# A change to a kernel

A Trainium2 kernel in raw Bass. Each change is traced through the code before it is run; then its result is given, and at the end why.

## The inputs

The reference program's inputs, by name, type and shape:

~~~text
x: float32 [30000, 512]
src: int32 [30000]
dst: int32 [30000]
L0_gnn_W1: float32 [512, 512]
L0_gnn_b1: float32 [512]
L0_gnn_gamma1: float32 [512]
L0_gnn_beta1: float32 [512]
L0_gnn_W2: float32 [512, 512]
L0_gnn_b2: float32 [512]
L0_gnn_gamma2: float32 [512]
L0_gnn_beta2: float32 [512]
L1_gnn_W: float32 [512, 512]
L1_gnn_b: float32 [512]
~~~

## The kernel

This version passes the check below. Parts that the changes do not touch are left out, as marked.

~~~python
from contextlib import ExitStack
import concourse.bass as bass
from concourse import mybir
P = 128
ALU = mybir.AluOpType
ACT = mybir.ActivationFunctionType
F32 = mybir.dt.float32
F32R = mybir.dt.float32r
BF16 = mybir.dt.bfloat16
I32 = mybir.dt.int32
EPS = 1e-5
SLOTS = 3
NORM_SLOTS = 6
CHUNKS = 2
WINDOW = CHUNKS * P
NOWHERE = 1 << 16
class Tile:
    def __init__(self, i, u, slots):
        self.i, self.u, self.slots = i, u, slots
    @property
    def n(self):
        return self.i * self.slots + self.u
    def after(self, k):
        return Tile(self.i + (self.u + k) // self.slots, (self.u + k) % self.slots, self.slots)
def run_tiles(engine, count, slots, body):
    rounds = (count - 1) // slots
    last = rounds - 1 if rounds > 2 else 1
    for n in range(slots):
        body(Tile(0, n, slots), n)
    if last > 1:
        with engine.Fori(1, last) as i:
            for u in range(slots):
                body(Tile(i, u, slots), None)
    for n in range(last * slots, count):
        body(Tile(n // slots, n % slots, slots), n)
def gnn_kernel(nc, x, src, dst, W1, b1, g1, be1, W2, b2, g2, be2, W3, b3, out, force_general=False):
    N, D = x.shape
    E = src.shape[0]
    NT = -(-N // P)
    NP = NT * P
    LAST = N - (NT - 1) * P
    NC = -(-E // P)
    EL = E - (NC - 1) * P
    KD = D // P
    THALF = [(h, min(P, NT - h * P)) for h in range(-(-NT // P))]
    CHALF = [(h, min(P, NC - h * P)) for h in range(-(-NC // P))]
    TRASH = NP + P
    ROWS = NP + 2 * P
    assert D == 512 and NT <= 2 * P and NC <= 2 * P and NT > 3 * SLOTS
    with ExitStack() as ctx:
        def sb(name, shape, dt=F32):
            return ctx.enter_context(nc.sbuf_tensor(name, shape, dt))
        def sem(name):
            return ctx.enter_context(nc.semaphore(name))
        def scratch(name, shape, dt=F32):
            return nc.dram_tensor(name, shape, dt, kind="Internal").ap()
        H = [scratch(f"H{q}", (2 * ROWS, D)) for q in range(3)]
        X2 = scratch("X2", (NP, D))
        SRC = scratch("src_padded", (E + 2 * WINDOW, 1), I32)
        DST = scratch("dst_padded", (E + 2 * WINDOW, 1), I32)
        ident = sb("ident", [P, P])
        ones = sb("ones", [P, P])
        before = sb("before", [P, P])
        after = sb("after", [P, P])
        col_i = sb("col_i", [P, 2 * P], I32)
        row_i = sb("row_i", [P, 1], I32)
        col = sb("col", [P, 2 * P])
        colb = sb("colb", [P, 2 * P], BF16)
        row = sb("row", [P, 2])
        neg_half = sb("neg_half", [P, 2 * P])
        dinv = sb("dinv", [P, NT])
        dinv2 = sb("dinv2", [P, NT])
        edge_to = sb("edge_to", [P, CHUNKS, NT])
        edge_from = sb("edge_from", [P, CHUNKS, NT], I32)
        rstd_x = sb("rstd_x", [P, NT])
        nb_x = sb("nb_x", [P, NT])
        general = sb("general", [P, 1], I32)
        Whi = [sb(f"Whi{q}", [P, KD, D], F32R) for q in range(3)]
        Wlo = [sb(f"Wlo{q}", [P, KD, D], F32R) for q in range(3)]
        vecs = [sb(f"vec{k}", [P, D]) for k in range(7)]
        bias_b, gamma_b, beta_b = vecs[0:3], vecs[3:5], vecs[5:7]
        Self = [sb(f"self{u}", [P, D]) for u in range(SLOTS)]
        G = [sb(f"g{u}", [P, CHUNKS, D]) for u in range(SLOTS)]
        S = [sb(f"s{u}", [P, CHUNKS, P]) for u in range(SLOTS)]
        Ahi = [sb(f"ahi{u}", [P, D], F32R) for u in range(SLOTS)]
        Alo = [sb(f"alo{u}", [P, D], F32R) for u in range(SLOTS)]
        Cv = [sb(f"conv{u}", [P, D]) for u in range(SLOTS)]
        Y = [sb(f"y{u}", [P, D]) for u in range(SLOTS)]
        Xt = [sb(f"x{u}", [P, D]) for u in range(SLOTS)]
        R = [sb(f"r{u}", [P, D]) for u in range(SLOTS)]
        X2t = [sb(f"x2{u}", [P, D]) for u in range(SLOTS)]
        Ho = [sb(f"ho{u}", [P, D]) for u in range(SLOTS)]
        small = [sb(f"small{u}", [P, 32]) for u in range(NORM_SLOTS)]
        idx = [sb(f"idx{u}", [P, CHUNKS], I32) for u in range(SLOTS)]
        bank = [ctx.enter_context(nc.psum_tensor(f"bank{b}", [P, 512], F32)) for b in range(8)]
        Agg, Out = bank[0:SLOTS], bank[SLOTS:2 * SLOTS]
        step = sem("prep_step")
        done = [0]
        def then(ins):
            done[0] += 1
            ins.then_inc(step, 1)
            return done[0]
        ints = sb("ints", [P, 2, WINDOW], I32)
        ints2 = sb("ints2", [P, 2, WINDOW], I32)
        fl = sb("fl", [P, 2, WINDOW])
        fl2 = sb("fl2", [P, 2, WINDOW])
        lo_t = sb("lo_t", [P, NC])
        hi_t = sb("hi_t", [P, NC])
        deg = sb("deg", [P, NT])
        oh_lo = [sb(f"oh_lo{u}", [P, P], BF16) for u in range(4)]
        oh_hi = [sb(f"oh_hi{u}", [P, 2 * P], BF16) for u in range(4)]
        cnt = sb("cnt", [P, 2])
        start_i = sb("start_i", [P, 2], I32)
        seen = sb("seen", [P, 2])
        ok = sb("ok", [P, 2])
        pad_i = sb("pad_i", [2, WINDOW], I32)
        loaded = sem("edges_loaded")
        weights = sem("weights_loaded")
        padded = sem("edges_padded")
        pads = sem("pads_written")
        consts = sem("consts_made")
        cols = sem("columns_made")
        dve1 = sem("dve_step")
        w_split = sem("weights_split")
        w_free = sem("weights_staged_free")
# ... lines 126 to 128 left out
        counted = sem("degrees_counted")
        windows = sem("windows_fetched")
        stage = [Self[0], Self[1], Self[2], Xt[0]]
        with nc.Block() as block:
            @block.sync
            def _(sp):
                sp.wait_ge(consts, 1)
                for h, rows in CHALF:
                    full = rows if h < len(CHALF) - 1 or EL == P else rows - 1
                    sp.dma_start(ints[0:full, h, 0:P],
                                 dst[h * P * P:(h * P + full) * P].rearrange("(c j) -> c j", j=P)).then_inc(loaded, 16)
                    if full < rows:
                        sp.dma_start(ints[full:rows, h, 0:EL],
                                     dst[(NC - 1) * P:E].rearrange("(a j) -> a j", a=1)).then_inc(loaded, 16)
                for a, b in ((src, SRC), (dst, DST)):
                    r = next(k for k in (16, 15, 12, 10, 8, 6, 5, 4, 3, 2, 1) if E % k == 0)
                    sp.dma_start(b[0:E, :].rearrange("(a j) o -> a (j o)", a=r),
                                 a.rearrange("(a j) -> a j", a=r)).then_inc(padded, 16)
                sp.wait_ge(pads, 1)
                sp.dma_start(SRC[E:E + 2 * WINDOW, :].rearrange("(a j) o -> a (j o)", a=2), pad_i[:, :])\
                    .then_inc(padded, 16)
                sp.wait_ge(padded, 48)
                sp.wait_ge(pads, 2)
                sp.dma_start(DST[E:E + 2 * WINDOW, :].rearrange("(a j) o -> a (j o)", a=2), pad_i[:, :])\
                    .then_inc(padded, 16)
                for k, v in enumerate((b1, b2, b3, g1, g2, be1, be2)):
                    sp.dma_start(vecs[k][:, :], v.rearrange("(a d) -> a d", a=1).broadcast_to([P, D]))\
                        .then_inc(weights, 16)
                for q, w in enumerate((W1, W2, W3)):
                    wv = w.rearrange("(k p) n -> k p n", p=P)
                    if q:
                        sp.wait_ge(w_free, 4 * q)
                    for k in range(KD):
                        sp.dma_start(stage[k][:, :], wv[k, :, :]).then_inc(weights, 16)
                sp.wait_ge(weights, 16 * (7 + 3 * KD))
                sp.wait_ge(padded, 64)
            @block.gpsimd
            def _(pool):
                nc.gpsimd.memset(ints[:, :, :], -1).then_inc(consts, 1)
                nc.gpsimd.iota(col_i[:, :], pattern=[[1, 2 * P]], base=0, channel_multiplier=0).then_inc(cols, 1)
                nc.gpsimd.iota(row_i[:, :], pattern=[[0, 1]], base=0, channel_multiplier=1).then_inc(cols, 1)
                nc.gpsimd.memset(pad_i[:, :], 0).then_inc(pads, 1)
                pool.wait_ge(padded, 48)
                nc.gpsimd.memset(pad_i[:, :], NP).then_inc(pads, 1)
                pool.wait_ge(counted, 2)
                nc.gpsimd.tensor_tensor(dinv[:, :], dinv2[:, :], neg_half[:, 0:NT], ALU.pow).then_inc(counted, 1)
                pool.wait_ge(counted, 5)
                pool.wait_ge(padded, 64)
                for h, rows in THALF:
                    for a, o in ((SRC, ints2), (DST, ints)):
                        pool.indirect_dma_start(
                            o[0:rows, h, :], None, a,
                            bass.IndirectOffsetOnAxis(ap=start_i[0:rows, h:h + 1], axis=0),
                            bounds_check=E, oob_is_err=False).then_inc(windows, 16)
            @block.scalar
            def _(act):
                for q in range(3):
                    for k in range(KD):
                        act.wait_ge(weights, 16 * (7 + KD * (q + 1)))
                        nc.scalar.activation(Whi[q][:, k, :], stage[k][:, :], ACT.Copy).then_inc(w_split, 1)
            @block.vector
            def _(dve):
                n = [0]
                def link(ins):
                    n[0] += 1
                    ins.then_inc(dve1, 1)
                    dve.wait_ge(dve1, n[0])
# ... lines 196 to 206 left out
                link(nc.vector.tensor_scalar(after[:, :], col[:, 0:P], row[:, 0:1], None, ALU.is_lt))
                dve.wait_ge(loaded, 16 * (len(CHALF) + (EL < P)))
                nc.vector.tensor_scalar(ints2[:, :, 0:P], ints[:, :, 0:P], 7, None, ALU.arith_shift_right)
                link(nc.vector.tensor_scalar(ints2[:, :, P:2 * P], ints[:, :, 0:P], P - 1, None, ALU.bitwise_and))
# ... lines 211 to 214 left out
                def one_hot(t, known):
                    if known is None or known >= 4:
                        dve.wait_ge(hot_used, t.n - 3)
                    nc.vector.tensor_scalar(oh_lo[t.u][:, :], colb[:, 0:P], lo_t[:, bass.ds(t.n, 1)], None,
                                            ALU.is_equal).then_inc(hot_made, 1)
                    nc.vector.tensor_scalar(oh_hi[t.u][:, 0:NT], colb[:, 0:NT], hi_t[:, bass.ds(t.n, 1)], None,
                                            ALU.is_equal).then_inc(hot_made, 1)
                run_tiles(dve, NC, 4, one_hot)
                dve.wait_ge(counted, 1)
                nc.vector.tensor_copy(deg[:, :], bank[2][:, 0:NT])
                nc.vector.tensor_scalar(dinv2[:, :], bank[2][:, 0:NT], 1.0, None, ALU.add).then_inc(counted, 1)
                dve.wait_ge(counted, 3)
                link(nc.vector.memset(cnt[:, :], 0.0))
                dve.wait_ge(turned, 3)
                for h, rows in THALF:
                    c = nc.vector.tensor_copy(cnt[0:rows, h:h + 1], bank[3][0:rows, h:h + 1])
                c.then_inc(turned, 1)
                dve.wait_ge(counted, 4)
                nc.vector.tensor_copy(start_i[:, 0:len(THALF)], bank[4][:, 0:len(THALF)]).then_inc(counted, 1)
                dve.wait_ge(windows, 32 * len(THALF))
                link(nc.vector.memset(seen[:, :], 0.0))
                for h, rows in THALF:
# ... lines 237 to 268 left out
                                                        ALU.add, ALU.mult))
                    link(nc.vector.tensor_scalar(fl2[r, h, :], fl2[r, h, :], float(NOWHERE), None, ALU.add))
                nc.vector.tensor_copy(ok[:, 0:1], ok[:, 1:2]).then_inc(turned, 1)
                dve.wait_ge(turned, 10)
                for k in range(CHUNKS):
                    c = nc.vector.tensor_copy(edge_from[:, k, :], bank[6 + k][:, 0:NT])
                for q in range(3):
                    for k in range(KD):
                        dve.wait_ge(w_split, KD * q + k + 1)
                        nc.vector.tensor_tensor(Wlo[q][:, k, :], stage[k][:, :], Whi[q][:, k, :].bitcast(F32),
                                                ALU.subtract).then_inc(w_free, 1)
            @block.tensor
            def _(pe):
                pe.wait_ge(turned, 1)
                pe.wait_ge(dve1, 5)
                for h, rows in CHALF:
                    nc.tensor.transpose(bank[0][:, h * P:h * P + rows], fl[0:rows, h, 0:P], ident[0:rows, 0:rows])
                    m = nc.tensor.transpose(bank[1][:, h * P:h * P + rows], fl[0:rows, h, P:2 * P],
                                            ident[0:rows, 0:rows])
                m.then_inc(turned, 1)
                def count(t, known):
                    pe.wait_ge(hot_made, 2 * t.n + 2)
                    m = nc.tensor.matmul(bank[2][:, 0:NT], oh_lo[t.u][:, :], oh_hi[t.u][:, 0:NT],
                                         start=(known == 0), stop=(known == NC - 1), skip_group_check=True)
                    m.then_inc(hot_used, 1)
                    if known == NC - 1:
                        pe.wait_ge(hot_used, NC)
                        nc.tensor.transpose(bank[7][0:P, 0:P], ident[:, :], ident[:, :]).then_inc(counted, 1)
                run_tiles(pe, NC, 4, count)
                pe.wait_ge(counted, 2)
                for h, rows in THALF:
                    m = nc.tensor.matmul(bank[3][0:rows, h:h + 1], deg[:, h * P:h * P + rows], ones[:, 0:1],
                                         start=True, stop=True, skip_group_check=True)
                m.then_inc(turned, 1)
                pe.wait_ge(turned, 4)
                for h, _ in THALF:
                    m = nc.tensor.matmul(bank[4][:, h:h + 1], before[:, :], cnt[:, h:h + 1], start=True, stop=(h == 0),
                                         skip_group_check=True)
                    if h:
                        m = nc.tensor.matmul(bank[4][:, h:h + 1], ones[:, :], cnt[:, 0:1], start=False, stop=True,
                                             skip_group_check=True)
                m.then_inc(counted, 1)
                pe.wait_ge(turned, 5)
                nc.tensor.matmul(bank[5][:, 0:1], ones[:, :], ok[:, 0:1], start=True, stop=True).then_inc(turned, 1)
                for after_step in (7, 9):
                    pe.wait_ge(turned, after_step)
                    for k in range(CHUNKS):
                        for h, rows in THALF:
                            m = nc.tensor.transpose(bank[6 + k][:, h * P:h * P + rows],
                                                    fl2[0:rows, h, k * P:(k + 1) * P], ident[0:rows, 0:rows])
                    m.then_inc(turned, 1)
# ... lines 320 to 323 left out
        NX = [*Self, *Xt]
        NH = [*Cv, *Y]
        def rows_of(known):
            return LAST if known == NT - 1 else P
        with nc.Block() as block:
            @block.sync
            def _(sp):
                def load(t, known):
                    r = rows_of(known)
                    if known is None or known >= NORM_SLOTS:
                        sp.wait_ge(hn_made, t.n - NORM_SLOTS + 1)
                    sp.dma_start(NX[t.u][0:r, :], x[bass.ds(t.n * P, r), :]).then_inc(x_in[t.u], 16)
                run_tiles(sp, NT, NORM_SLOTS, load)
                for u in range(NORM_SLOTS):
                    sp.wait_ge(x_in[u], 16 * len(range(u, NT, NORM_SLOTS)))
            @block.vector
            def _(dve):
                def keep(t):
                    m = small[t.u]
                    nc.vector.tensor_copy(rstd_x[:, bass.ds(t.n, 1)], m[:, 9:10])
                    nc.vector.scalar_tensor_tensor(nb_x[:, bass.ds(t.n, 1)], m[:, 6:7], -1.0, m[:, 9:10],
                                                   ALU.mult, ALU.mult)
                def coefs(t):
                    m = small[t.u]
                    nc.vector.tensor_tensor(m[:, 10:11], m[:, 9:10], dinv[:, bass.ds(t.n, 1)], ALU.mult)\
                        .then_inc(sc_made, 1)
                    dve.wait_ge(sc_made, t.n + 1)
                    nc.vector.scalar_tensor_tensor(m[:, 11:12], m[:, 6:7], -1.0, m[:, 10:11], ALU.mult, ALU.mult)\
                        .then_inc(co_made, 1)
                def stats(t, known):
                    m = small[t.u]
                    dve.wait_ge(x_in[t.u], 16 * (t.i + 1))
                    if known is None or known >= NORM_SLOTS:
                        dve.wait_ge(hn_made, t.n - NORM_SLOTS + 1)
                    nc.vector.bn_stats(m[:, 0:6], NX[t.u][:, :]).then_inc(st_made, 1)
                    if known != 0:
                        dve.wait_ge(rs_made, t.n)
                        dve.wait_ge(st_made, t.n + 1)
                        keep(t.after(-1))
                    else:
                        dve.wait_ge(st_made, 1)
                    nc.vector.bn_aggr(m[:, 6:8], m[:, 0:6]).then_inc(ag_made, 1)
                    if known != 0:
                        coefs(t.after(-1))
                    dve.wait_ge(ag_made, t.n + 1)
                    nc.vector.tensor_scalar(m[:, 8:9], m[:, 7:8], EPS, None, ALU.add).then_inc(ve_made, 1)
                    if known == NT - 1:
                        dve.wait_ge(rs_made, NT)
                        keep(t)
                        coefs(t)
                run_tiles(dve, NT, NORM_SLOTS, stats)
            @block.gpsimd
            def _(pool):
                def power(t, known):
                    m = small[t.u]
                    pool.wait_ge(ve_made, t.n + 1)
                    nc.gpsimd.tensor_tensor(m[:, 9:10], m[:, 8:9], neg_half[:, 0:1], ALU.pow).then_inc(rs_made, 1)
                run_tiles(pool, NT, NORM_SLOTS, power)
            @block.scalar
            def _(act):
                def store(t, known):
                    r = rows_of(known)
                    act.wait_ge(hn_made, t.n + 1)
                    act.dma_start(H[0][bass.ds(t.n * P, r), :], NH[t.u][0:r, :]).then_inc(h_out[t.u], 16)
                def normalise(t, known):
                    m = small[t.u]
                    act.wait_ge(co_made, t.n + 1)
                    if known is None or known >= NORM_SLOTS:
                        act.wait_ge(h_out[t.u], 16 * t.i)
                    nc.scalar.activation(NH[t.u][:, :], NX[t.u][:, :], ACT.Relu, bias=m[:, 11:12],
                                         scale=m[:, 10:11]).then_inc(hn_made, 1)
                    if known != 0:
                        store(t.after(-1), None)
                    if known == NT - 1:
                        store(t, known)
                run_tiles(act, NT, NORM_SLOTS, normalise)
                for u in range(NORM_SLOTS):
                    act.wait_ge(h_out[u], 16 * len(range(u, NT, NORM_SLOTS)))
# ... lines 402 to 404 left out
        def general_sums(q):
            def k(c):
                return q * NC + c
# ... lines 408 to 416 left out
                def fetch(c):
                    sp.dma_start(ints2[:, 0, 0:1], SRC[bass.ds(c * P, P), :]).then_inc(g_idx, 16)
                    sp.dma_start(ints2[:, 0, 1:2], DST[bass.ds(c * P, P), :]).then_inc(g_idx, 16)
                    sp.dma_start(row_i32, DST[bass.ds(c * P, P), :].rearrange("j o -> o j").broadcast_to([P, P]))\
                        .then_inc(g_idx, 16)
# ... lines 422 to 441 left out
            def general_vector(dve):
# ... lines 443 to 472 left out
                dve.wait_ge(g_add, 16 * k(NC))
            def general_tensor(pe):
                with pe.Fori(0, NC) as c:
                    pe.wait_ge(g_rows, 16 * (k(c) + 1))
                    pe.wait_ge(g_step, 7 * k(c) + 2)
                    nc.tensor.matmul(bank[6][:, :], M[:, 0:P], Gs[:, :], start=True, stop=True)\
                        .then_inc(g_sum, 1)
# ... lines 480 to 483 left out
            xt_in=[sem(f"xt_in{u}") for u in range(SLOTS)],
            ho_out=[sem(f"ho_out{u}") for u in range(SLOTS)],
            xo_out=[sem(f"xo_out{u}") for u in range(SLOTS)],
        )
        self_in, edge_in, xt_in, ho_out, xo_out = names.values()
        idx_made = sem("idx_made")
        s_made = sem("s_made")
        agg_done, hi_done, lo_done, main_done = sem("agg_done"), sem("hi_done"), sem("lo_done"), sem("main_done")
        conv_done, stats_done, mv_done, ve_done = sem("conv_done"), sem("stats_done"), sem("mv_done"), sem("ve_done")
        rstd_done, cg_done, y_done, gelu_done = sem("rstd_done"), sem("cg_done"), sem("y_done"), sem("gelu_done")
        h_done, r_done, rb_done = sem("h_done"), sem("r_done"), sem("rb_done")
        x2_done, st2_done, mv2_done, ve2_done = sem("x2_done"), sem("st2_done"), sem("mv2_done"), sem("ve2_done")
        rs2_done, sc2_done, co2_done, xb_done, res_done = (sem("rs2_done"), sem("sc2_done"), sem("co2_done"),
                                                           sem("xb_done"), sem("res_done"))
        def convolution(q):
            first, second, third = q == 0, q == 1, q == 2
            def uses(t, a_phase=q):
                return a_phase * len(range(t.u, NT, SLOTS)) + t.i + 1
            def upto(t, phase=q):
                return phase * NT + t.n + 1
            def wait_free(engine, s, t, known, phase=q):
                if known is not None and known < SLOTS:
                    if phase:
                        engine.wait_ge(s, phase * NT)
                else:
                    engine.wait_ge(s, phase * NT + t.n - SLOTS + 1)
            def shifted(known, k):
                return None if known is None else known + k
            general_sync, general_pool, general_vector, general_tensor = general_sums(q)
            def if_general(engine, program):
                flag = engine.value_load(general[0:1, 0:1], min_val=0, max_val=1)
                with engine.If(flag > 0):
                    program(engine)
                return flag
            with nc.Block() as block:
                @block.sync
                def _(sp):
                    general_reg = if_general(sp, general_sync)
                    def load_self(t, known):
                        r = rows_of(known)
                        wait_free(sp, agg_done, t, known)
                        sp.dma_start(Self[t.u][0:r, :], H[q][bass.ds(general_reg * ROWS + t.n * P, r), :])\
                            .then_inc(self_in[t.u], 16)
                    def load_x(t, known):
                        r = rows_of(known)
                        if second:
                            wait_free(sp, x2_done, t, known, 0)
                            sp.dma_start(Xt[t.u][0:r, :], x[bass.ds(t.n * P, r), :]).then_inc(xt_in[t.u], 16)
                        if third:
                            wait_free(sp, xb_done, t, known, 0)
                            sp.dma_start(Xt[t.u][0:r, :], X2[bass.ds(t.n * P, r), :]).then_inc(xt_in[t.u], 16)
                    def store(t, known):
                        r = rows_of(known)
                        if first:
                            sp.wait_ge(h_done, upto(t))
                            sp.dma_start(H[1][bass.ds(t.n * P, r), :], Ho[t.u][0:r, :]).then_inc(ho_out[t.u], 16)
                        if second:
                            sp.wait_ge(x2_done, upto(t, 0))
                            sp.dma_start(X2[bass.ds(t.n * P, r), :], X2t[t.u][0:r, :]).then_inc(xo_out[t.u], 16)
                            sp.wait_ge(h_done, upto(t))
                            sp.dma_start(H[2][bass.ds(t.n * P, r), :], Ho[t.u][0:r, :]).then_inc(ho_out[t.u], 16)
                        if third:
                            sp.wait_ge(res_done, upto(t, 0))
                            sp.dma_start(out[bass.ds(t.n * P, r), :], Cv[t.u][0:r, :]).then_inc(xo_out[t.u], 16)
                    def body(t, known):
                        if known == 0:
                            for k in range(3):
                                load_self(t.after(k), k)
                            for k in range(2):
                                load_x(t.after(k), k)
                        if known is None or known + 3 < NT:
                            load_self(t.after(3), shifted(known, 3))
                        if known is None or known + 2 < NT:
                            load_x(t.after(2), shifted(known, 2))
                        if known != 0:
                            store(t.after(-1), shifted(known, -1))
                        if known == NT - 1:
                            store(t, known)
                    run_tiles(sp, NT, SLOTS, body)
                    for u in range(SLOTS):
                        n = len(range(u, NT, SLOTS))
                        if not third:
                            sp.wait_ge(ho_out[u], 16 * (q + 1) * n)
                        if not first:
                            sp.wait_ge(xo_out[u], 16 * q * n)
                @block.gpsimd
                def _(pool):
                    if_general(pool, general_pool)
                    def indices(t, known):
                        if known is None or known >= SLOTS:
                            pool.wait_ge(edge_in[t.u], 16 * CHUNKS * (uses(t) - 1))
                        nc.gpsimd.tensor_copy(idx[t.u][:, :], edge_from[:, :, bass.ds(t.n, 1)]
                                              .rearrange("p k o -> p (k o)")).then_inc(idx_made, 1)
                    def gather_free(t, known):
                        wait_free(pool, agg_done, t, known)
                        pool.wait_ge(idx_made, upto(t))
                        pool.sem_inc(gather_go, 1)
                    def fetch(t):
                        for k in range(CHUNKS):
                            pool.indirect_dma_start(G[t.u][:, k, :], None, H[q][0:N, :],
                                                    bass.IndirectOffsetOnAxis(ap=idx[t.u][:, k:k + 1], axis=0),
                                                    bounds_check=N - 1, oob_is_err=False).then_inc(edge_in[t.u], 16)
                    def residual(t, known):
                        if second:
                            pool.wait_ge(r_done, upto(t, 0))
                            nc.gpsimd.tensor_tensor(R[t.u][:, :], R[t.u][:, :], beta_b[1][:, :], ALU.add)\
                                .then_inc(rb_done, 1)
                        if third:
                            pool.wait_ge(xt_in[t.u], 16 * (uses(t, 1)))
                            wait_free(pool, res_done, t, known, 0)
                            nc.gpsimd.tensor_tensor(R[t.u][:, :], Xt[t.u][:, :], bias_b[2][:, :], ALU.add)\
                                .then_inc(xb_done, 1)
                    def body(t, known):
                        if known == 0:
                            for k in range(3):
                                indices(t.after(k), k)
                                gather_free(t.after(k), k)
                                fetch(t.after(k))
                            residual(t, 0)
                        has3 = known is None or known + 3 < NT
                        if has3:
                            indices(t.after(3), shifted(known, 3))
                            gather_free(t.after(3), shifted(known, 3))
                            fetch(t.after(3))
                        if third and known != NT - 1:
                            residual(t.after(1), shifted(known, 1))
                        if not third:
                            m = small[t.u]
                            late = second and known != 0
                            c = slice(8, 25, 16) if late else slice(8, 9)
                            d = slice(9, 26, 16) if late else slice(9, 10)
                            pool.wait_ge(ve_done, upto(t))
                            nc.gpsimd.tensor_tensor(m[:, d], m[:, c], neg_half[:, 0:1 + late], ALU.pow)\
                                .then_inc(rstd_done, 1)
                        if second and known != NT - 1:
                            residual(t.after(1), shifted(known, 1))
                        elif second:
                            m = small[t.after(1).u]
                            pool.wait_ge(ve_done, upto(t) + 1)
                            nc.gpsimd.tensor_tensor(m[:, 25:26], m[:, 24:25], neg_half[:, 0:1], ALU.pow)\
                                .then_inc(rstd_done, 1)
                    run_tiles(pool, NT, SLOTS, body)
                @block.scalar
                def _(act):
                    def high(t):
                        act.wait_ge(agg_done, upto(t))
                        nc.scalar.activation(Ahi[t.u][:, :], Agg[t.u][:, :], ACT.Copy).then_inc(hi_done, 1)
                    def relu_x(t, known):
                        act.wait_ge(xt_in[t.u], 16 * uses(t, 0))
                        wait_free(act, y_done, t, known)
                        nc.scalar.activation(R[t.u][:, :], Xt[t.u][:, :], ACT.Relu, bias=nb_x[:, bass.ds(t.n, 1)],
                                             scale=rstd_x[:, bass.ds(t.n, 1)]).then_inc(r_done, 1)
                    def relu_x2(t, known):
                        m = small[t.after(1).u]
                        act.wait_ge(co2_done, upto(t, 0))
                        if known is None or known >= SLOTS:
                            act.wait_ge(ho_out[t.u], 16 * (uses(t) - 1))
                        nc.scalar.activation(Ho[t.u][:, :], X2t[t.u][:, :], ACT.Relu, bias=m[:, 27:28],
                                             scale=m[:, 26:27]).then_inc(h_done, 1)
                    def body(t, known):
                        if known == 0:
                            high(t)
                            high(t.after(1))
                            if second:
                                relu_x(t, 0)
                        if known is None or known + 2 < NT:
                            high(t.after(2))
                        if second and known != NT - 1:
                            relu_x(t.after(1), shifted(known, 1))
                        if second and known != 0:
                            relu_x2(t.after(-1), shifted(known, -1))
                        if not third:
                            act.wait_ge(y_done, upto(t))
                            nc.scalar.activation(Y[t.u][:, :], Y[t.u][:, :], ACT.Gelu).then_inc(gelu_done, 1)
                        if first:
                            if known is None or known >= SLOTS:
                                act.wait_ge(ho_out[t.u], 16 * (uses(t) - 1))
                            act.wait_ge(gelu_done, upto(t))
                            nc.scalar.activation(Ho[t.u][:, :], Y[t.u][:, :], ACT.Copy,
                                                 scale=dinv[:, bass.ds(t.n, 1)]).then_inc(h_done, 1)
                        if second and known == NT - 1:
                            relu_x2(t, known)
                    run_tiles(act, NT, SLOTS, body)
                @block.vector
                def _(dve):
                    if_general(dve, general_vector)
                    def select(t):
                        for k in range(CHUNKS):
                            i = nc.vector.tensor_scalar(S[t.u][:, k, :], col[:, 0:P], edge_to[:, k, bass.ds(t.n, 1)],
                                                        None, ALU.is_equal)
                        i.then_inc(s_made, 1)
                    def low(t):
                        dve.wait_ge(hi_done, upto(t))
                        nc.vector.tensor_tensor(Alo[t.u][:, :], Agg[t.u][:, :], Ahi[t.u][:, :].bitcast(F32),
                                                ALU.subtract).then_inc(lo_done, 1)
                    def x2_sum(t, known):
                        dve.wait_ge(gelu_done, upto(t))
                        if known is None or known >= SLOTS:
                            dve.wait_ge(xo_out[t.u], 16 * (uses(t, 0) - 1))
                            dve.wait_ge(h_done, upto(t) - SLOTS)
                        nc.vector.tensor_tensor(X2t[t.u][:, :], Xt[t.u][:, :], Y[t.u][:, :], ALU.add)\
                            .then_inc(x2_done, 1)
                    def x2_stats(t):
                        m = small[t.after(1).u]
                        dve.wait_ge(x2_done, upto(t, 0))
                        nc.vector.bn_stats(m[:, 16:22], X2t[t.u][:, :]).then_inc(st2_done, 1)
                    def x2_coefs(t):
                        m = small[t.after(1).u]
                        nc.vector.tensor_tensor(m[:, 26:27], m[:, 25:26], dinv[:, bass.ds(t.n, 1)], ALU.mult)\
                            .then_inc(sc2_done, 1)
                        dve.wait_ge(sc2_done, upto(t, 0))
                        nc.vector.scalar_tensor_tensor(m[:, 27:28], m[:, 22:23], -1.0, m[:, 26:27], ALU.mult, ALU.mult)\
                            .then_inc(co2_done, 1)
                    def select_next(t, known):
                        wait_free(dve, agg_done, t.after(3), shifted(known, 3))
                        select(t.after(3))
                    def var_eps(t, late):
                        m = small[t.u]
                        c = slice(7, 24, 16) if late else slice(7, 8)
                        d = slice(8, 25, 16) if late else slice(8, 9)
                        dve.wait_ge(mv_done, upto(t))
                        nc.vector.tensor_scalar(m[:, d], m[:, c], EPS, None, ALU.add).then_inc(ve_done, 1)
                    def body(t, known):
                        m = small[t.u]
                        late = second and known != 0
                        prev = t.after(-1)
                        has2, has3 = (known is None or known + k < NT for k in (2, 3))
                        if known == 0:
# ... lines 712 to 715 left out
                            low(t.after(1))
                        dve.wait_ge(main_done, upto(t))
                        if third:
                            dve.wait_ge(xb_done, upto(t, 0))
                            if known is None or known >= SLOTS:
                                dve.wait_ge(xo_out[t.u], 16 * (uses(t, 1) - 1))
                            nc.vector.scalar_tensor_tensor(Cv[t.u][:, :], Out[t.u][:, :], dinv[:, bass.ds(t.n, 1)],
                                                           R[t.u][:, :], ALU.mult, ALU.add).then_inc(res_done, 1)
                            if has3:
                                select_next(t, known)
                            if has2:
                                low(t.after(2))
                            return
                        nc.vector.scalar_tensor_tensor(Cv[t.u][:, :], Out[t.u][:, :], dinv[:, bass.ds(t.n, 1)],
                                                       bias_b[q][:, :], ALU.mult, ALU.add).then_inc(conv_done, 1)
                        dve.wait_ge(conv_done, upto(t))
                        nc.vector.bn_stats(m[:, 0:6], Cv[t.u][:, :]).then_inc(stats_done, 1)
                        if late:
                            x2_sum(prev, shifted(known, -1))
                        elif has3:
                            select_next(t, known)
                        dve.wait_ge(stats_done, upto(t))
                        dve.sem_inc(aggr_go, 1)
                        nc.vector.bn_aggr(m[:, 6:8], m[:, 0:6]).then_inc(mv_done, 1)
                        if late:
                            x2_stats(prev)
                        else:
                            var_eps(t, late)
                        dve.wait_ge(mv_done, upto(t))
                        nc.vector.scalar_tensor_tensor(Cv[t.u][:, :], Cv[t.u][:, :], m[:, 6:7], gamma_b[q][:, :],
                                                       ALU.subtract, ALU.mult).then_inc(cg_done, 1)
                        if late:
                            dve.wait_ge(st2_done, upto(prev, 0))
                            dve.sem_inc(aggr_go, 1)
                            nc.vector.bn_aggr(m[:, 22:24], m[:, 16:22]).then_inc(mv2_done, 1)
                            dve.wait_ge(mv2_done, upto(prev, 0))
# ... lines 752 to 782 left out
                def _(pe):
                    if_general(pe, general_tensor)
                    def aggregate(t, known):
                        pe.wait_ge(self_in[t.u], 16 * uses(t))
                        pe.wait_ge(edge_in[t.u], 16 * CHUNKS * uses(t))
                        pe.wait_ge(s_made, upto(t))
                        for f in range(KD):
                            fs = slice(f * P, (f + 1) * P)
                            nc.tensor.matmul(Agg[t.u][:, fs], Self[t.u][:, fs], ident[:, :], is_transpose=True,
                                             start=True, stop=False, skip_group_check=True)
                            for k in range(CHUNKS):
                                m = nc.tensor.matmul(Agg[t.u][:, fs], G[t.u][:, k, fs], S[t.u][:, k, :],
                                                     start=False, stop=(k == CHUNKS - 1), skip_group_check=True)
                        m.then_inc(agg_done, 1)
                    def multiply(t, known):
                        pe.wait_ge(hi_done, upto(t))
                        if not third:
                            wait_free(pe, conv_done, t, known)
                        else:
                            if known is not None and known < SLOTS:
                                pe.wait_ge(conv_done, 2 * NT)
                            else:
                                pe.wait_ge(res_done, t.n - SLOTS + 1)
                        n = 0
                        for a, w in ((Ahi, Whi), (Ahi, Wlo), (Alo, Whi)):
                            if a is Alo:
                                pe.wait_ge(lo_done, upto(t))
                            for f in range(KD):
                                m = nc.tensor.matmul(Out[t.u][:, :], a[t.u][:, f * P:(f + 1) * P], w[q][:, f, :],
                                                     start=(n == 0), stop=(n == 3 * KD - 1))
                                n += 1
                        m.then_inc(main_done, 1)
                    def body(t, known):
                        if known == 0:
                            aggregate(t, 0)
                        if known != NT - 1:
                            aggregate(t.after(1), shifted(known, 1))
                        multiply(t, known)
                    run_tiles(pe, NT, SLOTS, body)
        for q in range(3):
            convolution(q)
_INS = ['x', 'src', 'dst', 'L0_gnn_W1', 'L0_gnn_b1', 'L0_gnn_gamma1', 'L0_gnn_beta1', 'L0_gnn_W2', 'L0_gnn_b2',
        'L0_gnn_gamma2', 'L0_gnn_beta2', 'L1_gnn_W', 'L1_gnn_b']
def kernel(**inputs):
# ... lines 827 to 832 left out
    for name in _INS:
        a = _np.ascontiguousarray(inputs[name])
        arrays[f"in_{name}_dram"] = a
        args.append(nc.dram_tensor(f"in_{name}_dram", a.shape, _mybir.dt.from_np(a.dtype), kind="ExternalInput").ap())
    out = nc.dram_tensor("out_0_dram", inputs["x"].shape, _mybir.dt.float32, kind="ExternalOutput").ap()
# ... lines 838 to 841 left out
~~~

## The check

Each version is built for the chip and then run in the instruction-level simulator with its race detector on. The run must end, and the outputs must be finite and agree with the reference within bounds. A version can fail by a data race, a semaphore race, a deadlock, NaN or inf, wrong values, a read of memory that it has not written, or a refusal by the build. The simulator fills memory that was never written with NaN and refuses most reads of bytes that still belong to an earlier tile.

## Change 1, to the kernel above

~~~diff
--- before.py
+++ after.py
@@ -66,10 +66,16 @@
         row_i = sb("row_i", [P, 1], I32)
         col = sb("col", [P, 2 * P])
         colb = sb("colb", [P, 2 * P], BF16)
-        row = sb("row", [P, 2])
+        row = sb("row", [P, 3])
         neg_half = sb("neg_half", [P, 2 * P])
         dinv = sb("dinv", [P, NT])
-        dinv2 = sb("dinv2", [P, NT])
+        deg1 = sb("deg1", [P, NT])
+        eps2 = sb("eps2", [P, NT, 2])
+        sq_hi = sb("sq_hi", [P, 2, 3, P], F32R)
+        B3 = [sb(f"B3_{q}", [3, D], F32R) for q in range(2)]
+        b_hi = sb("b_hi", [3, D], F32R)
+        b_lo = sb("b_lo", [3, D])
+        SQ = scratch("SQ", (NT, 3 * P))
         edge_to = sb("edge_to", [P, CHUNKS, NT])
         edge_from = sb("edge_from", [P, CHUNKS, NT], I32)
         rstd_x = sb("rstd_x", [P, NT])
@@ -92,6 +98,7 @@
         Ho = [sb(f"ho{u}", [P, D]) for u in range(SLOTS)]
         small = [sb(f"small{u}", [P, 32]) for u in range(NORM_SLOTS)]
         idx = [sb(f"idx{u}", [P, CHUNKS], I32) for u in range(SLOTS)]
+        root = [sb(f"root{u}", [3, P], F32R) for u in range(SLOTS)]
         bank = [ctx.enter_context(nc.psum_tensor(f"bank{b}", [P, 512], F32)) for b in range(8)]
         Agg, Out = bank[0:SLOTS], bank[SLOTS:2 * SLOTS]
         step = sem("prep_step")
@@ -107,6 +114,8 @@
         lo_t = sb("lo_t", [P, NC])
         hi_t = sb("hi_t", [P, NC])
         deg = sb("deg", [P, NT])
+        sq = sb("sq", [P, NT])
+        roots, roots_out = sem("roots"), sem("roots_out")
         oh_lo = [sb(f"oh_lo{u}", [P, P], BF16) for u in range(4)]
         oh_hi = [sb(f"oh_hi{u}", [P, 2 * P], BF16) for u in range(4)]
         cnt = sb("cnt", [P, 2])
@@ -116,6 +125,7 @@
         pad_i = sb("pad_i", [2, WINDOW], I32)
         loaded = sem("edges_loaded")
         weights = sem("weights_loaded")
+        vectors = sem("vectors_loaded")
         padded = sem("edges_padded")
         pads = sem("pads_written")
         consts = sem("consts_made")
@@ -153,14 +163,20 @@
                     .then_inc(padded, 16)
                 for k, v in enumerate((b1, b2, b3, g1, g2, be1, be2)):
                     sp.dma_start(vecs[k][:, :], v.rearrange("(a d) -> a d", a=1).broadcast_to([P, D]))\
-                        .then_inc(weights, 16)
+                        .then_inc(vectors, 16)
                 for q, w in enumerate((W1, W2, W3)):
                     wv = w.rearrange("(k p) n -> k p n", p=P)
                     if q:
                         sp.wait_ge(w_free, 4 * q)
                     for k in range(KD):
                         sp.dma_start(stage[k][:, :], wv[k, :, :]).then_inc(weights, 16)
-                sp.wait_ge(weights, 16 * (7 + 3 * KD))
+                sp.wait_ge(roots, 3)
+                for h, rows in THALF:
+                    sp.dma_start(SQ[h * P:h * P + rows, :], sq_hi[0:rows, h, :, :].bitcast(F32).rearrange("p a j -> p (a j)"))\
+                        .then_inc(roots_out, 16)
+                sp.wait_ge(roots_out, 16 * len(THALF))
+                sp.wait_ge(vectors, 16 * 7)
+                sp.wait_ge(weights, 16 * 3 * KD)
                 sp.wait_ge(padded, 64)
             @block.gpsimd
             def _(pool):
@@ -171,7 +187,7 @@
                 pool.wait_ge(padded, 48)
                 nc.gpsimd.memset(pad_i[:, :], NP).then_inc(pads, 1)
                 pool.wait_ge(counted, 2)
-                nc.gpsimd.tensor_tensor(dinv[:, :], dinv2[:, :], neg_half[:, 0:NT], ALU.pow).then_inc(counted, 1)
+                nc.gpsimd.tensor_tensor(dinv[:, :], deg1[:, :], neg_half[:, 0:NT], ALU.pow).then_inc(counted, 1)
                 pool.wait_ge(counted, 5)
                 pool.wait_ge(padded, 64)
                 for h, rows in THALF:
@@ -184,7 +200,7 @@
             def _(act):
                 for q in range(3):
                     for k in range(KD):
-                        act.wait_ge(weights, 16 * (7 + KD * (q + 1)))
+                        act.wait_ge(weights, 16 * KD * (q + 1))
                         nc.scalar.activation(Whi[q][:, k, :], stage[k][:, :], ACT.Copy).then_inc(w_split, 1)
             @block.vector
             def _(dve):
@@ -222,8 +238,11 @@
                 run_tiles(dve, NC, 4, one_hot)
                 dve.wait_ge(counted, 1)
                 nc.vector.tensor_copy(deg[:, :], bank[2][:, 0:NT])
-                nc.vector.tensor_scalar(dinv2[:, :], bank[2][:, 0:NT], 1.0, None, ALU.add).then_inc(counted, 1)
+                nc.vector.tensor_scalar(deg1[:, :], bank[2][:, 0:NT], 1.0, None, ALU.add).then_inc(counted, 1)
                 dve.wait_ge(counted, 3)
+                nc.vector.tensor_scalar(eps2[:, :, 0], deg1[:, :], EPS, None, ALU.mult)
+                nc.vector.memset(eps2[:, :, 1], EPS)
+                nc.vector.tensor_tensor(sq[:, :], deg1[:, :], dinv[:, :], ALU.mult).then_inc(roots, 1)
                 link(nc.vector.memset(cnt[:, :], 0.0))
                 dve.wait_ge(turned, 3)
                 for h, rows in THALF:
@@ -272,6 +291,24 @@
                 dve.wait_ge(turned, 10)
                 for k in range(CHUNKS):
                     c = nc.vector.tensor_copy(edge_from[:, k, :], bank[6 + k][:, 0:NT])
+                dve.wait_ge(roots, 2)
+                for h, rows in THALF:
+                    r = slice(0, rows)
+                    nc.vector.tensor_copy(sq_hi[r, h, 0, :], bank[h][r, 0:P])
+                    link(nc.vector.tensor_copy(sq_hi[r, h, 1, :], bank[h][r, 0:P]))
+                    c = nc.vector.tensor_tensor(sq_hi[r, h, 2, :], bank[h][r, 0:P], sq_hi[r, h, 0, :].bitcast(F32),
+                                                ALU.subtract)
+                c.then_inc(roots, 1)
+                dve.wait_ge(vectors, 16 * 7)
+                link(nc.vector.tensor_scalar(row[:, 1:2], row[:, 0:1], 1.0, None, ALU.is_equal))
+                link(nc.vector.tensor_scalar(row[:, 2:3], row[:, 1:2], -1.0, 1.0, ALU.mult, ALU.add))
+                for q in range(2):
+                    b = bias_b[q][0:3, :]
+                    link(nc.vector.tensor_copy(b_hi[:, :], b))
+                    link(nc.vector.tensor_tensor(b_lo[:, :], b, b_hi[:, :].bitcast(F32), ALU.subtract))
+                    link(nc.vector.tensor_scalar(b_lo[:, :], b_lo[:, :], row[0:3, 1:2], None, ALU.mult))
+                    link(nc.vector.scalar_tensor_tensor(B3[q][:, :], b_hi[:, :].bitcast(F32), row[0:3, 2:3], b_lo[:, :],
+                                                        ALU.mult, ALU.add))
                 for q in range(3):
                     for k in range(KD):
                         dve.wait_ge(w_split, KD * q + k + 1)
@@ -310,6 +347,10 @@
                 m.then_inc(counted, 1)
                 pe.wait_ge(turned, 5)
                 nc.tensor.matmul(bank[5][:, 0:1], ones[:, :], ok[:, 0:1], start=True, stop=True).then_inc(turned, 1)
+                pe.wait_ge(roots, 1)
+                for h, rows in THALF:
+                    m = nc.tensor.transpose(bank[h][0:rows, 0:P], sq[:, h * P:h * P + rows], ident[:, :])
+                m.then_inc(roots, 1)
                 for after_step in (7, 9):
                     pe.wait_ge(turned, after_step)
                     for k in range(CHUNKS):
@@ -487,9 +528,10 @@
         )
         self_in, edge_in, xt_in, ho_out, xo_out = names.values()
         idx_made = sem("idx_made")
+        root_in = [sem(f"root_in{u}") for u in range(SLOTS)]
         s_made = sem("s_made")
         agg_done, hi_done, lo_done, main_done = sem("agg_done"), sem("hi_done"), sem("lo_done"), sem("main_done")
-        conv_done, stats_done, mv_done, ve_done = sem("conv_done"), sem("stats_done"), sem("mv_done"), sem("ve_done")
+        stats_done, mv_done, ve_done = sem("stats_done"), sem("mv_done"), sem("ve_done")
         rstd_done, cg_done, y_done, gelu_done = sem("rstd_done"), sem("cg_done"), sem("y_done"), sem("gelu_done")
         h_done, r_done, rb_done = sem("h_done"), sem("r_done"), sem("rb_done")
         x2_done, st2_done, mv2_done, ve2_done = sem("x2_done"), sem("st2_done"), sem("mv2_done"), sem("ve2_done")
@@ -524,6 +566,11 @@
                         wait_free(sp, agg_done, t, known)
                         sp.dma_start(Self[t.u][0:r, :], H[q][bass.ds(general_reg * ROWS + t.n * P, r), :])\
                             .then_inc(self_in[t.u], 16)
+                    def load_root(t, known):
+                        if not third:
+                            wait_free(sp, main_done, t, known)
+                            sp.dma_start(root[t.u][:, :].bitcast(F32), SQ[bass.ds(t.n, 1), :].rearrange("o (a j) -> (o a) j", a=3))\
+                                .then_inc(root_in[t.u], 16)
                     def load_x(t, known):
                         r = rows_of(known)
                         if second:
@@ -551,10 +598,12 @@
                                 load_self(t.after(k), k)
                             for k in range(2):
                                 load_x(t.after(k), k)
+                                load_root(t.after(k), k)
                         if known is None or known + 3 < NT:
                             load_self(t.after(3), shifted(known, 3))
                         if known is None or known + 2 < NT:
                             load_x(t.after(2), shifted(known, 2))
+                            load_root(t.after(2), shifted(known, 2))
                         if known != 0:
                             store(t.after(-1), shifted(known, -1))
                         if known == NT - 1:
@@ -702,7 +751,8 @@
                         c = slice(7, 24, 16) if late else slice(7, 8)
                         d = slice(8, 25, 16) if late else slice(8, 9)
                         dve.wait_ge(mv_done, upto(t))
-                        nc.vector.tensor_scalar(m[:, d], m[:, c], EPS, None, ALU.add).then_inc(ve_done, 1)
+                        nc.vector.tensor_tensor(m[:, d], m[:, c], eps2[:, bass.ds(t.n, 1), 0:1 + late]
+                                                .rearrange("p o k -> p (o k)"), ALU.add).then_inc(ve_done, 1)
                     def body(t, known):
                         m = small[t.u]
                         late = second and known != 0
@@ -726,10 +776,7 @@
                             if has2:
                                 low(t.after(2))
                             return
-                        nc.vector.scalar_tensor_tensor(Cv[t.u][:, :], Out[t.u][:, :], dinv[:, bass.ds(t.n, 1)],
-                                                       bias_b[q][:, :], ALU.mult, ALU.add).then_inc(conv_done, 1)
-                        dve.wait_ge(conv_done, upto(t))
-                        nc.vector.bn_stats(m[:, 0:6], Cv[t.u][:, :]).then_inc(stats_done, 1)
+                        nc.vector.bn_stats(m[:, 0:6], Out[t.u][:, :]).then_inc(stats_done, 1)
                         if late:
                             x2_sum(prev, shifted(known, -1))
                         elif has3:
@@ -742,7 +789,7 @@
                         else:
                             var_eps(t, late)
                         dve.wait_ge(mv_done, upto(t))
-                        nc.vector.scalar_tensor_tensor(Cv[t.u][:, :], Cv[t.u][:, :], m[:, 6:7], gamma_b[q][:, :],
+                        nc.vector.scalar_tensor_tensor(Cv[t.u][:, :], Out[t.u][:, :], m[:, 6:7], gamma_b[q][:, :],
                                                        ALU.subtract, ALU.mult).then_inc(cg_done, 1)
                         if late:
                             dve.wait_ge(st2_done, upto(prev, 0))
@@ -797,10 +844,10 @@
                     def multiply(t, known):
                         pe.wait_ge(hi_done, upto(t))
                         if not third:
-                            wait_free(pe, conv_done, t, known)
+                            wait_free(pe, cg_done, t, known)
                         else:
                             if known is not None and known < SLOTS:
-                                pe.wait_ge(conv_done, 2 * NT)
+                                pe.wait_ge(cg_done, 2 * NT)
                             else:
                                 pe.wait_ge(res_done, t.n - SLOTS + 1)
                         n = 0
@@ -809,8 +856,11 @@
                                 pe.wait_ge(lo_done, upto(t))
                             for f in range(KD):
                                 m = nc.tensor.matmul(Out[t.u][:, :], a[t.u][:, f * P:(f + 1) * P], w[q][:, f, :],
-                                                     start=(n == 0), stop=(n == 3 * KD - 1))
+                                                     start=(n == 0), stop=(third and n == 3 * KD - 1))
                                 n += 1
+                        if not third:
+                            pe.wait_ge(root_in[t.u], 16 * uses(t))
+                            m = nc.tensor.matmul(Out[t.u][:, :], root[t.u][:, :], B3[q][:, :], start=False, stop=True)
                         m.then_inc(main_done, 1)
                     def body(t, known):
                         if known == 0:
~~~

### Trace

1. Hunks in order.
- `row` grows to 3 columns and `dinv2` becomes `deg1`. New: `eps2`, `sq_hi`, `B3`, `b_hi`, `b_lo`, DRAM `SQ`, `root`, `sq`; semaphores `roots`, `roots_out`, `vectors`, `root_in`.
- Sync preparation: the vectors count on `vectors`, the weights on `weights`, and `SQ` is stored after `roots` 3.
- Pool reads `deg1`; the scalar engine waits `16 * KD * (q + 1)`.
- Vector preparation: `eps2`, `sq`, the copies out of `bank[h]`, `row[:, 1:3]`, `B3`.
- PE preparation: `sq` is transposed into `bank[h]`.
- Convolution: `conv_done` goes, `load_root` comes, `var_eps` adds `eps2`, statistics and centring read `Out`, `multiply` waits `cg_done`, and one K=3 matmul is added.

2. Is the algebra right? Formerly conv = dinv·Out + b, then normalised with EPS. Dividing by dinv gives Out + sqrt(deg1)·b, and the variance scales by deg1, so EPS becomes EPS·deg1. `sq = deg1 * dinv` with `dinv = deg1^-0.5` is sqrt(deg1), and `eps2[:, :, 0]` is deg1·EPS. The normalised rows are the same, so gamma and beta still fit. The third layer keeps its dinv and bias.

3. Does the bias product use the right rows? `row[:, 1:2]` is 1 on partition 1 only, and `row[:, 2:3]` is 1 minus that: 1, 0, 1. `B3` rows are b_hi, b_lo, b_hi. `sq_hi` planes are hi, hi, lo. The sum is hi·b_hi + hi·b_lo + lo·b_hi; only lo·lo is missing, which is tiny.

4. Orders in vector preparation. `counted` goes 1 (PE), 2 (vector, `deg1`), 3 (pool, `dinv`). The vector engine waits 3 before reading both; pool's wait on 2 also covers the completion of `deg1`. `sq` increments `roots` to 1, PE waits 1 and makes 2, the vector engine waits 2 and makes 3, sync waits 3. Each value has one possible source at its wait.

5. Is `bank[0]` or `bank[1]` still in use when `sq` is transposed? They held the edge transposes copied to `lo_t` and `hi_t` before `one_hot`. The vector queue is FIFO and `roots` 1 comes after those reads, with the `counted` handshakes between. Lines 237-268 are left out, so a later reader of these banks cannot be checked. PE's next printed transposes use banks 6 and 7. The vector copies begin only after `roots` 2, so no two engines meet in a bank.

6. Is the same-engine read after write in the split ordered? Planes 0 and 1 are copied, and the second is `link`ed; its completion follows plane 0's on the in-order queue. Then the subtraction reads plane 0 and one PSUM operand, which is legal. Each step for `B3` is linked, and `b_hi` is overwritten for q=1 only after the linked use for q=0. `bias_b` is read after `vectors` 112, the full seven DMAs.

7. Can preparation deadlock? Sync waits `w_free` 4 and 8 before `roots`. The vector engine needs `roots` 2 from PE and `vectors` 112; sync issued those vectors before the weights. PE needs only `roots` 1 and `turned` 6-9, which do not depend on sync's tail. So the vector engine reaches `w_free`, and sync proceeds. The scalar waits are 64, 128, 192; group q+1 is issued only after `w_free` of group q, so no count mixes.

8. `SQ` layout: `deg[:, t]` holds partition j of tile t. The transpose of `sq` puts tile t on partition t of half h, so `SQ` row t holds 3 × 128 values. For NT in one or two halves, rows 0..NT-1 are all written, and sync waits `roots_out` 16 per half. The load view `(o a) j` of one row is three runs of 128, contiguous, into `root` `[3, P]`.

9. Root slots. SP body 0 loads roots 0, 1 and 2. Body 1 loads root 3 after `main_done` >= q·NT+1, so the matmul on slot 0 has finished. Body n loads n+2 after `main_done` n, covering tile n-1, the same slot. The last load is NT-1 in body NT-3. `root_in[u]` reaches `16 * uses(t)` in phases 0 and 1, and the next DMA on that semaphore follows the PE wait through `main_done`; no count mixes.

10. Could the new SP wait form a cycle? Body n waits main(n-1). That needs root(n-1) from body n-3, and PE runs `aggregate(n)` first, whose self rows came in body n-3. main(n-1) also needs cg(n-4), already behind main(n-4). In phase 1, `load_x(n+2)` waits x2 of tile n-1, done in vector body n, which needs main(n) and root(n) from body n-2, plus self(n+1) from body n-2. No loop.

11. `Out` lifetime. Now both `bn_stats` and the centring read `Out[t.u]`. `multiply(t+3)` waits `cg_done` t+1, incremented by the later reader. Phase 2 starts with `cg_done` >= 2·NT, one per tile over two phases. A different tile's bank is written meanwhile, so there is no collision. Removing `conv_done` also removes its waits; `Cv` is no longer written before statistics, and the reads rest on `main_done`. `Cv` is rewritten by the same engine that forms y, behind its own wait for `stats_done` of the later tile, which covers the earlier y; the y line is left out, with 752-782.

12. Accumulation: the first of 12 matmuls has start, and `stop` moves to the K=3 one with `start=False` in the same columns, so it adds to all 512 columns. It carries `main_done`, and per the Trainium skill's TensorE page matmuls complete in program order. Operands start at partition 0, both F32R.

13. `var_eps`: plain is `[P,1]` from column 0. Late takes m columns 7 and 23 with `eps2[:, n, 0:2]` = (deg1·EPS, EPS). Column 23 is the X2 variance, which needs plain EPS. Shapes are `[P,2]` on each side. A last-tile add for column 24 is in left-out lines.

14. `row[:, 1:2]` is overwritten: does something later need the old value? Its earlier use and `general_vector` are left out; printed convolution code does not read `row`. This remains an unseen risk.

15. Space: about 12.8 KB plus 12·NT bytes (at most 3 KB) is added. The printed tensors come to roughly 164 KB, far below 208 KiB with this.

16. Forecast: no fault follows from the printed lines. The riskiest new access is the centring read of `Out` while PE wants the bank again, closed by `wait_free(pe, cg_done, t, known)`. Next is `root` reuse, closed by the `main_done` wait. A pass is expected, with some doubt left for the hidden uses of `row` and banks 0 and 1.

Verdict before the run: it passes the check (chance of passing: 87 in 100).

### Result

The version passed the check.

## Why change 1 passed

A near version failed with a semaphore race:

~~~text
SemaphoreRace: DVE (I-352) waits for semaphore $104 weights_loaded >= 112, which can be met by SP (I-63) (incremented it to 16), SP (I-64) (incremented it to 32), SP (I-65) (incremented it to 48), SP (I-66) (incremented it to 64), SP (I-67) (incremented it to 80), SP (I-68) (incremented it to 96), SP (I-69) (incremented it to 112) and also by SP (I-67) (incremented it to 80), SP (I-68) (incremented it to 96), SP (I-69) (incremented it to 112), SP (I-70) (incremented it to 128), SP (I-71) (incremented it to 144), SP (I-72) (incremented it to 160), SP (I-73) (incremented it to 176): on hardware the wait may pass after either.
~~~

From that version to this one:

~~~diff
--- before.py
+++ after.py
@@ -126,4 +126,5 @@
         loaded = sem("edges_loaded")
         weights = sem("weights_loaded")
+        vectors = sem("vectors_loaded")
         padded = sem("edges_padded")
         pads = sem("pads_written")
@@ -163,5 +164,5 @@
                 for k, v in enumerate((b1, b2, b3, g1, g2, be1, be2)):
                     sp.dma_start(vecs[k][:, :], v.rearrange("(a d) -> a d", a=1).broadcast_to([P, D]))\
-                        .then_inc(weights, 16)
+                        .then_inc(vectors, 16)
                 for q, w in enumerate((W1, W2, W3)):
                     wv = w.rearrange("(k p) n -> k p n", p=P)
@@ -175,5 +176,6 @@
                         .then_inc(roots_out, 16)
                 sp.wait_ge(roots_out, 16 * len(THALF))
-                sp.wait_ge(weights, 16 * (7 + 3 * KD))
+                sp.wait_ge(vectors, 16 * 7)
+                sp.wait_ge(weights, 16 * 3 * KD)
                 sp.wait_ge(padded, 64)
             @block.gpsimd
@@ -199,5 +201,5 @@
                 for q in range(3):
                     for k in range(KD):
-                        act.wait_ge(weights, 16 * (7 + KD * (q + 1)))
+                        act.wait_ge(weights, 16 * KD * (q + 1))
                         nc.scalar.activation(Whi[q][:, k, :], stage[k][:, :], ACT.Copy).then_inc(w_split, 1)
             @block.vector
@@ -298,5 +300,5 @@
                                                 ALU.subtract)
                 c.then_inc(roots, 1)
-                dve.wait_ge(weights, 16 * 7)
+                dve.wait_ge(vectors, 16 * 7)
                 link(nc.vector.tensor_scalar(row[:, 1:2], row[:, 0:1], 1.0, None, ALU.is_equal))
                 link(nc.vector.tensor_scalar(row[:, 2:3], row[:, 1:2], -1.0, 1.0, ALU.mult, ALU.add))
~~~

The place most easily broken is the new early read of the biases. The vector engine builds `B3` from `bias_b[q][0:3, :]` while `sp` may still be loading weights.

In the near version the seven vector loads and the weight loads all incremented `weights`, and the vector engine waited `dve.wait_ge(weights, 16 * 7)`. The first four weight loads, into `stage[k]`, follow without a wait because `if q:` skips it for q = 0. Eleven DMAs can thus add 176. The message shows 112 met by SP (I-63) to (I-69), or by a set that ends with (I-70) to (I-73). The instructions are likely the seven vector loads and the four loads of W1, which fits the counts. A bias row could then be read before it lands.

The passing version gives the seven loads their own `vectors`, whose total is exactly 112, so `dve.wait_ge(vectors, 16 * 7)` can be met only by all of them. The weight waits drop the 7: 64, 128 and 192 on the scalar engine. Each is the full total issued so far, because a later group waits for `w_free`.

The rule comes from the message. The Trainium skill's page on DMA bandwidth and descriptors agrees: a load's increment of 16 arrives in parts, so DMAs in flight on one semaphore can fill each other's count. A wrong bias on a chip was not run.

The trace in hindsight. Step 6 comes closest: "`bias_b` is read after `vectors` 112, the full seven DMAs". It states the count but not why a shared `weights` would fail, and step 16 ranks `Out` and `root` as the risks instead. Step 7 rightly finds that the weight groups do not mix.

Step 7 is false in "PE needs only `roots` 1 and `turned` 6-9". Before it makes `roots` 2, PE waits among others for `dve1` 5, `hot_made`, `counted` 2 and `turned` 1, 4 and 5; its waits for `turned` 7 and 9 come afterwards. The no-deadlock finding stands.

Step 5 rests on left-out lines for who read banks 0 and 1, and step 14 for other uses of `row`. The pass settles both for the simulator run.

To carry over. When a change adds an early wait for part of the DMAs that count on one semaphore, add up every DMA that may already be issued at that wait, except those ordered after the increments that the wait counts; if the total exceeds the awaited value, that part needs its own semaphore or such an order, or the wait must take the full total.
